# A change to a kernel

A Trainium2 kernel in raw Bass. Each change is traced through the code before it is run; then its result is given, and at the end why.

## The inputs

The reference program's inputs, by name, type and shape:

~~~text
L0_attn_x: float32 [4, 1024, 128]
L0_attn_w_qkv: float32 [128, 384]
L0_attn_b_qkv: float32 [384]
L0_attn_w_out: float32 [128, 128]
L0_attn_b_out: float32 [128]
L0_attn_w1_rpe: float32 [1, 32]
L0_attn_b1_rpe: float32 [32]
L0_attn_w2_rpe: float32 [32, 16]
L0_attn_b2_rpe: float32 [16]
L0_ffn_router_w: float32 [8, 128]
L0_ffn_w_gate: float32 [8, 128, 256]
L0_ffn_w_up: float32 [8, 128, 256]
L0_ffn_w_down: float32 [8, 256, 128]
~~~

## The kernel

This version passes the check below. Parts that the changes do not touch are left out, as marked.

~~~python
import concourse.bass as bass
from concourse import mybir
from contextlib import ExitStack
FP32 = mybir.dt.float32
BF16 = mybir.dt.bfloat16
U32 = mybir.dt.uint32
ALU = mybir.AluOpType
ACT = mybir.ActivationFunctionType
AX = mybir.AxisListType
BATCH, SEQ, DM = 4, 1024, 128
HEADS, DH = 16, 8
RPE = 32
EXPERTS, HID = 8, 256
P = 128
TILES = BATCH * SEQ // P
CH = SEQ // P
GROUPS = TILES // 4
PLANES = 3
# ... lines 19 to 24 stand in the diff
STEPS = UNITS * CH
LEAD = 12
LAG = 3
NORM_AT, SHIFT_AT, COPY_AT = 4, 6, 7
ADDED = (0, 4)
HALVED = (2,)
BODY = 8 * CH
FIRST = 24
TURNS = (STEPS - FIRST - LEAD) // BODY
LOOP_END = FIRST + TURNS * BODY
# ... lines 35 to 48 left out
def wait_apart(engine, semaphore, value, passed):
    engine.wait_ge(semaphore, value)
    engine.sem_inc(passed, 1)
def build(nc, x, w_qkv, b_qkv, w_out, b_out, w1, b1, w2, b2, router_w, w_gate, w_up, w_down, rel_log, out):
    q_planes = nc.dram_tensor("q_planes", [BATCH, HEADS, PLANES * DH, SEQ], BF16).ap()
    k_planes = nc.dram_tensor("k_planes", [BATCH, HEADS, (2 * PLANES - 1) * DH, SEQ], BF16).ap()
    bias_rows = nc.dram_tensor("bias_rows", [2, HEADS, NREL], FP32).ap()
    with ExitStack() as ctx:
        def sb(name, shape, dt=FP32):
            return ctx.enter_context(nc.sbuf_tensor(name, shape, dt))
        xall = sb("xall", [P, TILES, DM])
        vall = sb("vall", [P, TILES, DM])
        oall = sb("oall", [P, TILES, DM])
        wg = sb("wg", [P, EXPERTS, HID])
        wu = sb("wu", [P, EXPERTS, HID])
        wd = sb("wd", [P, EXPERTS, 2, DM])
        wout = sb("wout", [P, DM])
        bout = sb("bout", [P, DM])
        wr = sb("wr", [P, EXPERTS])
        ident = sb("ident", [P, P])
        identb = sb("identb", [P, P], BF16)
# ... lines 70 to 95 stand in the diff
        bq = sb("bq", [P, 1])
        bk = sb("bk", [P, 1])
        bv = sb("bv", [P, DM])
        rel = sb("rel", [RPE, NREL])
        hid = sb("hid", [RPE, NREL])
        w1c = sb("w1c", [RPE, 1])
# ... lines 102 to 116 stand in the diff
        qr = sb("qr", [P, 512])
        x_loaded = sem("x_loaded")
        small_loaded = sem("small_loaded")
# ... lines 120 to 125 stand in the diff
        hidden_ready = sem("hidden_ready")
        bias_ps = sem("bias_ps")
        bias_chain = sem("bias_chain")
        bias_ready = sem("bias_ready")
        ebias_ready = sem("ebias_ready")
        bias_stored = sem("bias_stored")
        xn_ready = sem("xn_ready")
# ... lines 133 to 145 stand in the diff
                sp.dma_start(rel[:, :], rel_log.partition_broadcast(RPE)).then_inc(small_loaded, 16)
                for dst, src in ((w1c, w1.rearrange("a j -> j a")), (b1c, b1.rearrange("(j a) -> j a", a=1)),
                                 (w2s, w2), (b2c, b2.rearrange("(h a) -> h a", a=1)),
                                 (wqkv, w_qkv), (bq, b_qkv[0:DM].rearrange("(c a) -> c a", a=1)),
                                 (bk, b_qkv[DM:2 * DM].rearrange("(c a) -> c a", a=1)),
                                 (bv, b_qkv[2 * DM:3 * DM].partition_broadcast(P))):
                    sp.dma_start(dst[:, :], src).then_inc(small_loaded, 16)
                for dst, src in ((wout[:, :], w_out), (bout[:, :], b_out.partition_broadcast(P)),
                                 (wr[:, :], router_w), (wg[:, :, :], w_gate.rearrange("e d h -> d e h")),
                                 (wu[:, :, :], w_up.rearrange("e d h -> d e h")),
# ... lines 156 to 174 stand in the diff
            def _(pool):
                pool.memset(ident[:, :], 0.0).then_inc(const_ready, 1)
                pool.memset(identb[:, :], 0.0).then_inc(const_ready, 1)
                pool.memset(minus_half[:, :], -0.5).then_inc(const_ready, 1)
                pool.iota(iota8[:, :], pattern=[[1, EXPERTS]], base=0, channel_multiplier=0,
                          allow_small_or_imprecise_dtypes=True).then_inc(const_ready, 1)
                pool.memset(mirror[:, :], 0.0).then_inc(const_ready, 1)
                pool.wait_ge(const_ready, 5)
                for m in (ident, identb):
                    pool.affine_select(out=m[:, :], in_=m[:, :], compare_op=ALU.not_equal, fill=1.0, base=0,
# ... lines 185 to 207 stand in the diff
                    act.dma_start(xall[:, b * CH:(b + 1) * CH, :], x[b].rearrange("(c p) d -> p c d", p=P))\
                       .then_inc(x_loaded, 16)
# ... lines 210 to 252 stand in the diff
                        last = nc.vector.tensor_scalar(
# ... lines 254 to 293 stand in the diff
                for i in range(4):
# ... lines 295 to 334 stand in the diff
        max_ps = [ps[:, 2 * i:2 * i + 2, :].rearrange("p a b -> p (a b)") for i in range(2)]
        exp_ps = [ps[:, 4 + h, :] for h in range(2)]
# ... lines 337 to 345 stand in the diff
        norm_ps = sem("norm_ps")
        pv_done = sem("pv_done")
        max_done = sem("max_done")
        shifts_high = sem("shifts_high")
        shifts_ready = sem("shifts_ready")
        bias_added = sem("bias_added")
        recip_done = sem("recip_done")
# ... lines 353 to 359 left out
        def count_steps(r, i, more=0):
            return i * BODY + (r + more)
        def count_halves(r, i, more):
            return i * (2 * BODY) + (2 * r + more)
        def count_units(r, i, more=0, per=1):
            return i * (BODY // CH * per) + (r // CH + more) * per
        def run_steps(engine, step):
            for g in range(-LEAD, FIRST):
                step(g, 0, g)
            with engine.Fori(0, TURNS) as i:
                for r in range(FIRST, FIRST + BODY):
                    step(r, i, r)
            for g in range(LOOP_END, STEPS + CH):
                step(g, 0, g)
        def added_halves(k):
            return 2 if k in ADDED else 1 if k in HALVED else 0
        added_before = [sum(added_halves(c) for c in range(k)) for k in range(CH + 1)]
        multiplied_before = [sum(1 for c in range(k) if c not in ADDED) for k in range(CH + 1)]
# ... lines 378 to 407 stand in the diff
                    for u in range(8, 16):
                        unit(u, i)
            @block.gpsimd
            def _(pool):
                def step(r, i, g):
                    k, turn = r % CH, r // (BATCH * CH) % 2
                    if not exists("exp", g) or k in ADDED:
                        return
                    if r % (BATCH * CH) == min(set(range(CH)) - set(ADDED)):
                        pool.wait_ge(mul_tab_loaded[turn], i * 16 + (r // (2 * BATCH * CH) + 1) * 16)
                    pool.wait_ge(exp_done, count_halves(r, i, 2))
                    here = slice(512, SEQ) if k in HALVED else slice(0, SEQ)
                    pool.tensor_tensor(prob[k][:, here], prob[k][:, here], mul_tab[turn][:, k * P:k * P + SEQ][:, here],
                                       ALU.mult).then_inc(bias_multiplied, 1)
                run_steps(pool, step)
            @block.scalar
            def _(act):
                def step(r, i, g):
                    k, u = r % CH, r // CH
                    if k == COPY_AT and exists("shift", g - k + SHIFT_AT):
                        act.wait_ge(shift_ps, count_units(r, i, 2))
                        nc.scalar.copy(qst[(u + 1) % 4][ROWS:KROWS, :], shift_rows[(u + 1) % 2])\
                          .then_inc(shift_copied, 1)
                    if exists("exp", g) and k == 0:
                        if u >= 2:
                            act.wait_ge(pv_done, count_units(r, i, -1, CH))
                        b, h8 = u % BATCH, i * (2 * DH) + u // BATCH * DH
                        nc.scalar.copy(vst[u % 2][:, :, 0:DH], vall[:, b * CH:(b + 1) * CH, bass.ds(h8, DH)])\
                          .then_inc(v_staged, 1)
                    if exists("exp", g):
                        if r >= CH:
                            act.wait_ge(pv_done, count_steps(r, i, 1 - CH))
                        for h in range(2):
                            if h < added_halves(k):
                                act.wait_ge(bias_added, count_units(r, i, 0, added_before[CH])
                                            + (added_before[k] + h + 1))
                            else:
                                act.wait_ge(exp_scores, count_halves(r, i, h + 1))
                            nc.scalar.activation(prob[k][:, h * 512:(h + 1) * 512], exp_ps[h], ACT.Exp)\
                              .then_inc(exp_done, 1)
                    if k == LAG and u >= 1 and exists("norm", g - k + NORM_AT):
                        act.wait_ge(pv_done, count_units(r, i, 0, CH))
                        if u >= 3:
                            act.wait_ge(norm_ps, count_units(r, i, -2))
                        nc.scalar.copy(ot_sb[(u - 1) % 2][:, :], ot_ps[(u - 1) % 2]).then_inc(ot_copied, 1)
                run_steps(act, step)
            @block.vector
            def _(dve):
                def step(r, i, g):
                    k, u = r % CH, r // CH
                    if exists("exp", g):
                        turn = r // (BATCH * CH) % 2
                        for h in range(added_halves(k)):
                            at = k * P + h * 512
                            dve.wait_ge(exp_scores, count_halves(r, i, h + 1))
                            nc.vector.tensor_tensor(exp_ps[h], exp_ps[h], bias_tab[turn][:, at:at + 512], ALU.add)\
                              .then_inc(bias_added, 1)
                    if exists("max", g):
                        a = r + LEAD
                        ka, ua, turn = a % CH, a // CH, a // (BATCH * CH) % 2
                        if a % (BATCH * CH) == 0:
                            dve.wait_ge(bias_tab_loaded[turn], i * 16 + (a // (2 * BATCH * CH) + 1) * 16)
                        if ka == 0 and ua >= 2:
                            dve.wait_ge(shifts_ready, count_units(a, i, -1))
                        wait_apart(dve, max_scores, count_steps(a, i, 1), dve_waits)
                        nc.vector.tensor_tensor_reduce(
                            out=max_ps[k % 2], in0=max_ps[k % 2],
                            in1=bias_tab[turn][:, ka * P:ka * P + SEQ], scale=1.0,
                            scalar=-3.0e38, op0=ALU.add, op1=ALU.max,
                            accum_out=row_max[ua % 2][:, ka:ka + 1]).then_inc(max_done, 1)
                    if exists("max", g) and ka == CH - 1:
                        dve.wait_ge(max_done, count_steps(a, i, 1))
                        if ua >= 1:
                            dve.wait_ge(shift_ps, count_units(a, i))
                        nc.vector.tensor_scalar(shifts[:, 0:CH * SHIFT_ROWS:SHIFT_ROWS + 1], row_max[ua % 2][:, :],
                                                -1.0, None, ALU.mult).then_inc(shifts_high, 1)
                        dve.wait_ge(shifts_high, count_units(a, i, 1))
                        nc.vector.scalar_tensor_tensor(shifts[:, CH:CH * SHIFT_ROWS:SHIFT_ROWS + 1],
                                                       row_max[ua % 2][:, :], -1.0,
                                                       shifts[:, 0:CH * SHIFT_ROWS:SHIFT_ROWS + 1],
                                                       ALU.mult, ALU.subtract).then_inc(shifts_ready, 1)
                    if exists("norm", g):
                        dve.wait_ge(norm_ps, count_units(r, i))
                        o = norm_in[(u - 1) % 2].rearrange("p (i j c) -> p i j c", i=2, j=4)
                        nc.vector.reciprocal(rden[u % 2][:, :, :], o[:, :, :, DH]).then_inc(recip_done, 1)
                        dve.wait_ge(recip_done, count_units(r, i))
                        b, h8 = (u - 1) % BATCH, i * (2 * DH) + (u - 1) // BATCH * DH
                        dst = oall[:, b * CH:(b + 1) * CH, bass.ds(h8, DH)].rearrange("p (j i) d -> p i j d", j=4)
                        nc.vector.tensor_tensor(dst, o[:, :, :, 0:DH],
                                                rden[u % 2][:, :, :].unsqueeze(3).to_broadcast([P, 2, 4, DH]), ALU.mult)\
                          .then_inc(norm_done, 1)
                run_steps(dve, step)
                dve.wait_ge(norm_done, UNITS)
            @block.tensor
            def _(pe):
                def step(r, i, g):
                    k, u = r % CH, r // CH
                    if exists("max", g):
                        a = r + LEAD
                        ka, ua = a % CH, a // CH
                        if ka == 0:
                            pe.wait_ge(qk_loaded[ua % 4], i * (2 * 96) + (ua // 4 + 1) * 96)
                        if g + LEAD >= 2:
                            pe.wait_ge(max_done, count_steps(a, i, -1))
                        q, kk, dst = qst[ua % 4], kst[ua % 4], max_ps[k % 2]
                        for c in range(2):
                            last = nc.tensor.matmul(dst[:, c * 512:(c + 1) * 512], q[0:ROWS, ka * P:(ka + 1) * P],
                                                    kk[0:ROWS, c * 512:(c + 1) * 512], start=True, stop=True)
                        last.then_inc(max_scores, 1)
                    if exists("exp", g):
                        if k == 0:
                            pe.wait_ge(shift_copied, count_units(r, i, 1))
                        for h in range(2):
                            if g >= 1:
                                pe.wait_ge(exp_done, count_halves(r, i, h - 1))
                            nc.tensor.matmul(exp_ps[h], kst[u % 4][0:KROWS, k * P:(k + 1) * P],
                                             qst[u % 4][0:KROWS, h * 512:(h + 1) * 512], start=True, stop=True)\
                              .then_inc(exp_scores, 1)
                    if exists("pv", g):
# ... lines 527 to 535 left out
                        for j in range(4):
                            last = nc.tensor.matmul(ot_ps[uc % 2][32 * j:32 * j + 32, :], vst[uc % 2][:, kc, :],
# ... lines 538 to 540 left out
                    if exists("norm", g):
                        pe.wait_ge(ot_copied, count_units(r, i))
                        for c in range(2):
                            last = nc.tensor.transpose(norm_in[(u - 1) % 2][:, c * P:(c + 1) * P],
                                                       ot_sb[(u - 1) % 2][:, c * P:(c + 1) * P], ident[:, :])
                        last.then_inc(norm_ps, 1)
                    if exists("shift", g):
# ... lines 548 to 550 left out
                        for c in range(CH):
                            last = nc.tensor.transpose(shift_rows[(u + 1) % 2][:, c * P:(c + 1) * P],
                                                       shifts[:, c * SHIFT_ROWS:(c + 1) * SHIFT_ROWS], identb[:, :])
                        last.then_inc(shift_ps, 1)
                run_steps(pe, step)
def finish(nc, out, xall, oall, wg, wu, wd, wout, bout, wr, ident, iota8, minus_half, ps):
    out_t = out.rearrange("b (c p) d -> p (b c) d", p=P)
    with ExitStack() as ctx:
        def sb(name, shape, dt=FP32):
            return ctx.enter_context(nc.sbuf_tensor(name, shape, dt))
        def sem(name):
            return ctx.enter_context(nc.semaphore(name))
# ... lines 563 to 565 left out
        stats = sb("stats2", [P, 4, 6])
        mv = sb("mv2", [P, 4, 2])
        rstd = sb("rstd2", [P, 4])
        xn = sb("xn2", [P, 4, DM])
        xt = [sb(f"xt{i}", [P, 512]) for i in range(2)]
# ... lines 571 to 573 left out
        at = sb("at", [P, 4, 2])
# ... lines 575 to 591 left out
        rstd_ready = sem("rstd_ready2")
        xn_ready = sem("xn_ready2")
        xt_ps = sem("xt_ps2")
        xt_ready = sem("xt_ready2")
# ... lines 596 to 601 left out
        pool_waits = sem("pool_waits3")
# ... lines 603 to 625 left out
        def known(j, least):
            return not isinstance(j, int) or j >= least
        with nc.Block() as block:
            @block.sync
            def _(sp):
                def store(j, t):
                    sp.wait_ge(added, j * EXPERTS + EXPERTS)
                    sp.dma_start(out_t[:, bass.ds(j * 4, 4), :], y[t][:, :, :]).then_inc(stored[t], 16)
# ... lines 634 to 636 left out
                for t in range(2):
                    sp.wait_ge(stored[t], GROUPS // 2 * 16)
            @block.gpsimd
            def _(pool):
                with pool.Fori(0, GROUPS) as j:
                    wait_apart(pool, var_ready, j + 1, pool_waits)
                    pool.tensor_scalar(rstd[:, :], mv[:, :, 1], 1e-5, None, ALU.add).then_inc(pow_chain, 1)
                    pool.wait_ge(pow_chain, j + 1)
                    pool.tensor_tensor(rstd[:, :], rstd[:, :], minus_half[:, 0:4], ALU.pow).then_inc(rstd_ready, 1)
            @block.scalar
            def _(act):
                def front(n, j, t):
                    if n == 0:
                        if known(j, 1):
                            act.wait_ge(o_t_ps, j)
                        nc.scalar.copy(o_in[:, :, :], oall[:, bass.ds(j * 4, 4), :]).then_inc(o_staged, 1)
                    if n == 1:
# ... lines 654 to 656 left out
                        nc.scalar.copy(o_t[:, :], side_ps[0]).then_inc(o_t_ready, 1)
                    if n == 2:
                        act.wait_ge(xt_ps, j + 1)
                        nc.scalar.copy(xt[t][:, :], side_ps[0]).then_inc(xt_ready, 1)
# ... lines 661 to 672 left out
            def _(dve):
                def front(n, j, t):
                    base = j * CHAIN
                    if n == 1:
# ... lines 677 to 682 left out
                        nc.vector.tensor_tensor(y[t][:, :, :], side_ps[1].rearrange("p (q c) -> p q c", q=4),
                                                xall[:, bass.ds(j * 4, 4), :], ALU.add).then_inc(chain, 1)
# ... lines 685 to 696 left out
                    if n == 2:
                        dve.wait_ge(var_ready, j + 1)
                        dve.wait_ge(rstd_ready, j + 1)
# ... lines 700 to 703 left out
                    if n == 3:
# ... lines 705 to 716 left out
                        nc.vector.tensor_copy(at[:, :, :], top_at[:, :, 0:2]).then_inc(chain, 1)
                        dve.wait_ge(sig_ready, j + 1)
                        nc.vector.tensor_tensor(total[:, :], sig[:, :, 0], sig[:, :, 1], ALU.add).then_inc(chain, 1)
                        dve.wait_ge(chain, base + 7)
                        nc.vector.tensor_scalar(total[:, :], total[:, :], 1e-10, None, ALU.add).then_inc(chain, 1)
# ... lines 722 to 768 left out
            def _(pe):
                def front(n, j, t):
                    if n == 0:
                        pe.wait_ge(o_staged, j + 1)
                        if known(j, 1):
                            pe.wait_ge(xt_ready, j)
# ... lines 775 to 785 left out
                    if n == 2:
# ... lines 787 to 789 left out
                        last.then_inc(xt_ps, 1)
                    if n == 3:
                        pe.wait_ge(xt_ready, j + 1)
# ... lines 793 to 809 left out
                def expert(e, j, t):
                    if e == 0:
                        pe.wait_ge(xt_ready, j + 1)
# ... lines 813 to 828 left out
def kernel(**inputs):
# ... lines 830 to 834 left out
    rel = _np.minimum(_np.arange(1 - SEQ, SEQ + 1, dtype=_np.float32), SEQ - 1)
# ... lines 836 to 852 left out
~~~

## The check

Each version is built for the chip and then run in the instruction-level simulator with its race detector on. The run must end, and the outputs must be finite and agree with the reference within bounds. A version can fail by a data race, a semaphore race, a deadlock, NaN or inf, wrong values, a read of memory that it has not written, or a refusal by the build. The simulator fills memory that was never written with NaN and refuses most reads of bytes that still belong to an earlier tile.

## Change 1, to the kernel above

~~~diff
--- before.py
+++ after.py
@@ -19,6 +19,7 @@
 ROWS = 96
 SHIFT_ROWS = 2 * CH
 KROWS = ROWS + SHIFT_ROWS
+PLANE_WORDS = PLANES * TILES * P
 TABW = SEQ + SEQ - P
 NREL = 2 * SEQ
 UNITS = HEADS * BATCH
@@ -70,26 +71,41 @@
         mirror = sb("mirror", [P, P])
         iota8 = sb("iota8", [P, EXPERTS])
         minus_half = sb("minus_half", [P, TILES])
-        area = sb("area", [P, 8 * SEQ + 4 * TABW])
+        area = sb("area", [P, PLANE_WORDS + 2 * TABW])
         ps = ctx.enter_context(nc.psum_tensor("ps", [P, 8, 512], FP32))
         qst = [sb(f"qst{i}", [P, SEQ], BF16) for i in range(4)]
         kst = [sb(f"kst{i}", [P, SEQ], BF16) for i in range(4)]
         vst = [sb(f"vst{i}", [P, CH, 32]) for i in range(2)]
         shifts = sb("shifts", [P, CH * SHIFT_ROWS], BF16)
+        tabs = [[area[:, at + i * TABW:at + (i + 1) * TABW] for i in range(2)] for at in (PLANE_WORDS, CH * SEQ)]
+        tabs_loaded = [[ctx.enter_context(nc.semaphore(f"tab{i}_{n}_loaded")) for n in range(2)] for i in range(2)]
+        qk_loaded = [ctx.enter_context(nc.semaphore(f"qk_loaded{i}")) for i in range(4)]
+        def load_tabs(sp, h, turn):
+            for n in range(2):
+                at = bias_rows[n, h, 0:TABW]
+                sp.dma_start(tabs[turn][n], bass.AP(at.tensor, at.offset, [[1, P], [1, TABW]]))\
+                  .then_inc(tabs_loaded[turn][n], 16)
+        def load_operands(sp, head, b, buf):
+            for n in range(PLANES):
+                rows = slice(n * PLANES * DH, (n + 1) * PLANES * DH)
+                sp.dma_start(qst[buf][rows, :], q_planes[b, head, :, :]).then_inc(qk_loaded[buf], 16)
+                sp.dma_start(kst[buf][rows, :], k_planes[b, head, n * DH:(n + PLANES) * DH, :])\
+                  .then_inc(qk_loaded[buf], 16)
         prepare(nc, x, w_qkv, b_qkv, w_out, b_out, w1, b1, w2, b2, router_w, w_gate, w_up, w_down, rel_log,
                 q_planes, k_planes, bias_rows, xall, vall, wg, wu, wd, wout, bout, wr, ident, identb, mirror, iota8,
-                minus_half, area, ps, qst, kst, vst, shifts)
-        attend(nc, q_planes, k_planes, bias_rows, vall, oall, ident, identb, area, ps, qst, kst, vst, shifts)
+                minus_half, area, ps, qst, kst, vst, shifts, load_tabs, load_operands)
+        attend(nc, vall, oall, ident, identb, area, tabs, tabs_loaded, qk_loaded, ps, qst, kst, vst, shifts,
+               load_tabs, load_operands)
         finish(nc, out, xall, oall, wg, wu, wd, wout, bout, wr, ident, iota8, minus_half, ps)
 def prepare(nc, x, w_qkv, b_qkv, w_out, b_out, w1, b1, w2, b2, router_w, w_gate, w_up, w_down, rel_log,
             q_planes, k_planes, bias_rows, xall, vall, wg, wu, wd, wout, bout, wr, ident, identb, mirror, iota8,
-            minus_half, area, ps, qst, kst, vst, shifts):
+            minus_half, area, ps, qst, kst, vst, shifts, load_tabs, load_operands):
     with ExitStack() as ctx:
         def sb(name, shape, dt=FP32):
             return ctx.enter_context(nc.sbuf_tensor(name, shape, dt))
         def sem(name):
             return ctx.enter_context(nc.semaphore(name))
-        half = PLANES * TILES * P // 2
+        half = PLANE_WORDS // 2
         qp = area[:, 0:half].bitcast(BF16).rearrange("p (j t) -> p j t", j=PLANES)
         kp = area[:, half:2 * half].bitcast(BF16).rearrange("p (j t) -> p j t", j=PLANES)
         wqkv = sb("wqkv", [P, 3 * DM])
@@ -102,15 +118,15 @@
         b1c = sb("b1c", [RPE, 1])
         w2s = sb("w2s", [RPE, HEADS])
         b2c = sb("b2c", [HEADS, 1])
-        bias = sb("bias", [HEADS, NREL])
-        ebias = sb("ebias", [HEADS, NREL])
+        bias = rel[0:HEADS, :]
+        ebias = hid[0:HEADS, :]
         bmax = sb("bmax", [HEADS, 1])
         stats = sb("stats", [P, TILES, 6])
         mv = sb("mv", [P, TILES, 2])
         rstd = sb("rstd", [P, TILES])
         xn = sb("xn", [P, 4, DM])
-        xt = sb("xt", [P, 512])
-        xt_rev = sb("xt_rev", [P, 512])
+        xt = [sb(f"xt_q{i}", [P, 512]) for i in range(2)]
+        xt_rev = [sb(f"xt_rev{i}", [P, 512]) for i in range(2)]
         qf = sb("qf", [P, 512])
         kf = sb("kf", [P, 512])
         kr = sb("kr", [P, 512])
@@ -120,6 +136,7 @@
         weights_loaded = sem("weights_loaded")
         const_ready = sem("const_ready")
         v_zeroed = sem("v_zeroed")
+        operands_cleared = sem("operands_cleared")
         stats_ready = sem("stats_ready")
         aggr_ready = sem("aggr_ready")
         rstd_ready = sem("rstd_ready")
@@ -133,13 +150,34 @@
         xt_ps = sem("xt_ps")
         xt_ready = sem("xt_ready")
         qkv_ps = sem("qkv_ps")
-        kf_ready = sem("kf_ready")
+        k_first = sem("k_first")
+        k_rest = sem("k_rest")
+        k_second = sem("k_second")
+        k_split = sem("k_split")
+        q_scaled = sem("q_scaled")
+        q_first = sem("q_first")
+        q_rest = sem("q_rest")
+        q_second = sem("q_second")
+        q_split = sem("q_split")
         v_ready = sem("v_ready")
-        split = sem("split")
-        ksplit = sem("ksplit")
         planes_stored = sem("planes_stored")
         pool_waits = sem("pool_waits1")
-        xt_bank, q_bank, k_bank, v_bank, xt_rev_bank = (ps[:, i, :] for i in range(5))
+        xt_bank, xt_rev_bank = ps[:, 0, :], ps[:, 1, :]
+        q_bank, k_bank, v_bank = ([ps[:, 2 + 3 * t + n, :] for t in range(2)] for n in range(3))
+        def tokens(j):
+            return bass.ds(j * 512, 512)
+        def tokens_rev(j, t):
+            return bass.ds((j + (1 - 2 * t)) * 512, 512)
+        def run_pairs(engine, step):
+            for t in range(2):
+                step(t, t)
+            with engine.Fori(1, BATCH - 1) as b:
+                for t in range(2):
+                    step(b * 2 + t, t)
+            for t in range(2):
+                step(GROUPS - 2 + t, t)
+        def known(j, least):
+            return not isinstance(j, int) or j >= least
         with nc.Block() as block:
             @block.sync
             def _(sp):
@@ -156,19 +194,26 @@
                                  (wd[:, :, :, :], w_down.rearrange("e (c h) d -> h e c d", c=2))):
                     sp.dma_start(dst, src).then_inc(weights_loaded, 16)
                 sp.wait_ge(bias_ready, 1)
-                sp.dma_start(bias_rows[0, :, :], bias[:, :]).then_inc(bias_stored, 16)
+                sp.dma_start(bias_rows[0, :, :], bias).then_inc(bias_stored, 16)
                 sp.wait_ge(ebias_ready, 1)
-                sp.dma_start(bias_rows[1, :, :], ebias[:, :]).then_inc(bias_stored, 16)
-                with sp.Fori(0, BATCH) as b:
-                    sp.wait_ge(split, b * 10 + 10)
+                sp.dma_start(bias_rows[1, :, :], ebias).then_inc(bias_stored, 16)
+                sp.wait_ge(bias_stored, 32)
+                load_tabs(sp, 0, 0)
+                def store_planes(b):
+                    sp.wait_ge(q_split, b * 2 + 2)
                     for j in range(PLANES):
                         sp.dma_start(q_planes[b, :, j * DH:(j + 1) * DH, :], qp[:, j, bass.ds(b * SEQ, SEQ)])\
                           .then_inc(planes_stored, 16)
-                    sp.wait_ge(ksplit, b * 8 + 8)
+                    sp.wait_ge(k_split, b * 2 + 2)
                     for j in range(2 * PLANES - 1):
                         sp.dma_start(k_planes[b, :, j * DH:(j + 1) * DH, :],
                                      kp[:, j % PLANES, bass.ds(b * SEQ, SEQ)]).then_inc(planes_stored, 16)
-                sp.wait_ge(bias_stored, 32)
+                store_planes(0)
+                sp.wait_ge(operands_cleared, 1)
+                for b in range(1, BATCH):
+                    store_planes(b)
+                    sp.wait_ge(planes_stored, b * (3 * PLANES - 1) * 16)
+                    load_operands(sp, 0, b - 1, b - 1)
                 sp.wait_ge(planes_stored, BATCH * (3 * PLANES - 1) * 16)
                 sp.wait_ge(weights_loaded, 6 * 16)
             @block.gpsimd
@@ -185,23 +230,25 @@
                                        pattern=[[-1, P]], channel_multiplier=1).then_inc(const_ready, 1)
                 pool.affine_select(out=mirror[:, :], in_=mirror[:, :], compare_op=ALU.not_equal, fill=1.0,
                                    base=1 - P, pattern=[[1, P]], channel_multiplier=1).then_inc(const_ready, 1)
-                pool.wait_ge(aggr_ready, 1)
-                pool.tensor_scalar(rstd[:, :], mv[:, :, 1], 1e-5, None, ALU.add).then_inc(rstd_ready, 1)
-                pool.wait_ge(rstd_ready, 1)
-                pool.tensor_tensor(rstd[:, :], rstd[:, :], minus_half[:, :], ALU.pow).then_inc(rstd_ready, 1)
-                def split_k(j, side):
-                    here = bass.ds((j + 1 - 2 * side) * 512, 512)
-                    pool.wait_ge(kf_ready, j + 1)
-                    pool.tensor_copy(kp[:, 0, here], kf[:, :]).then_inc(ksplit, 1)
-                    wait_apart(pool, ksplit, j * 4 + 1, pool_waits)
-                    pool.tensor_tensor(kr[:, :], kf[:, :], kp[:, 0, here], ALU.subtract).then_inc(ksplit, 1)
-                    pool.wait_ge(ksplit, j * 4 + 2)
-                    pool.tensor_copy(kp[:, 1, here], kr[:, :]).then_inc(ksplit, 1)
-                    wait_apart(pool, ksplit, j * 4 + 3, pool_waits)
-                    pool.tensor_tensor(kp[:, 2, here], kr[:, :], kp[:, 1, here], ALU.subtract).then_inc(ksplit, 1)
-                with pool.Fori(0, BATCH) as b:
-                    for side in range(2):
-                        split_k(b * 2 + side, side)
+                for b in range(BATCH):
+                    rows = slice(b * CH, (b + 1) * CH)
+                    pool.wait_ge(aggr_ready, b + 1)
+                    pool.tensor_scalar(rstd[:, rows], mv[:, rows, 1], 1e-5, None, ALU.add).then_inc(rstd_ready, 1)
+                    pool.wait_ge(rstd_ready, 2 * b + 1)
+                    pool.tensor_tensor(rstd[:, rows], rstd[:, rows], minus_half[:, rows], ALU.pow)\
+                        .then_inc(rstd_ready, 1)
+                def last_plane(j, t):
+                    wait_apart(pool, k_second, j + 1, pool_waits)
+                    pool.tensor_tensor(kp[:, 2, tokens_rev(j, t)], kr[:, :], kp[:, 1, tokens_rev(j, t)],
+                                       ALU.subtract).then_inc(k_split, 1)
+                def step(j, t):
+                    if known(j, 1):
+                        last_plane(j - 1, 1 - t)
+                    wait_apart(pool, k_first, j + 1, pool_waits)
+                    pool.tensor_tensor(kr[:, :], kf[:, :], kp[:, 0, tokens_rev(j, t)], ALU.subtract)\
+                        .then_inc(k_rest, 1)
+                run_pairs(pool, step)
+                last_plane(GROUPS - 1, 1)
             @block.scalar
             def _(act):
                 for b in range(BATCH):
@@ -210,43 +257,51 @@
                 act.wait_ge(small_loaded, 9 * 16)
                 nc.scalar.activation(hid[:, :], rel[:, :], ACT.Relu, bias=b1c[:, :], scale=w1c[:, :])\
                   .then_inc(hidden_ready, 1)
-                act.wait_ge(bias_ready, 1)
-                nc.scalar.activation(ebias[:, :], bias[:, :], ACT.Exp).then_inc(ebias_ready, 1)
-                with act.Fori(0, GROUPS) as j:
+                def second_planes(j, t):
+                    act.wait_ge(q_rest, j + 1)
+                    nc.scalar.copy(qp[:, 1, tokens(j)], qr[:, :]).then_inc(q_second, 1)
+                    act.wait_ge(k_rest, j + 1)
+                    nc.scalar.copy(kp[:, 1, tokens_rev(j, t)], kr[:, :]).then_inc(k_second, 1)
+                def step(j, t):
                     act.wait_ge(xt_ps, j + 1)
-                    nc.scalar.copy(xt[:, :], xt_bank)
-                    nc.scalar.copy(xt_rev[:, :], xt_rev_bank).then_inc(xt_ready, 1)
+                    if known(j, 2):
+                        act.wait_ge(qkv_ps, j - 1)
+                    nc.scalar.copy(xt[t][:, :], xt_bank)
+                    nc.scalar.copy(xt_rev[t][:, :], xt_rev_bank).then_inc(xt_ready, 1)
+                    if known(j, 1):
+                        second_planes(j - 1, 1 - t)
+                    act.wait_ge(qkv_ps, j + 1)
+                    nc.scalar.activation(kp[:, 0, tokens_rev(j, t)], k_bank[t], ACT.Identity, bias=bk[:, :])
+                    nc.scalar.activation(kf[:, :], k_bank[t], ACT.Identity, bias=bk[:, :]).then_inc(k_first, 1)
+                    act.wait_ge(q_scaled, j + 1)
+                    nc.scalar.copy(qp[:, 0, tokens(j)], qf[:, :]).then_inc(q_first, 1)
+                    if isinstance(j, int) and j == 1:
+                        act.wait_ge(bias_ready, 1)
+                        nc.scalar.activation(ebias, bias, ACT.Exp).then_inc(ebias_ready, 1)
+                run_pairs(act, step)
+                second_planes(GROUPS - 1, 1)
             @block.vector
             def _(dve):
-                nc.vector.memset(shifts[:, :], 0.0)
                 for i in range(4):
                     nc.vector.memset(qst[i][64:ROWS, :], 0.0)
                     nc.vector.memset(kst[i][64:ROWS, :], 0.0)
-                    nc.vector.memset(kst[i][ROWS:KROWS, :], 1.0)
+                    last = nc.vector.memset(kst[i][ROWS:KROWS, :], 1.0)
+                last.then_inc(operands_cleared, 1)
+                for b in range(BATCH):
+                    dve.wait_ge(x_loaded, b * 16 + 16)
+                    for tile in range(b * CH, (b + 1) * CH):
+                        last = nc.vector.bn_stats(stats[:, tile, :], xall[:, tile, :])
+                    last.then_inc(stats_ready, 1)
+                    dve.wait_ge(stats_ready, b + 1)
+                    for tile in range(b * CH, (b + 1) * CH):
+                        last = nc.vector.bn_aggr(mv[:, tile, :], stats[:, tile, :])
+                    last.then_inc(aggr_ready, 1)
+                nc.vector.memset(shifts[:, :], 0.0)
                 nc.vector.memset(vst[0][:, :, :], 0.0)
                 nc.vector.memset(vst[1][:, :, :], 0.0).then_inc(v_zeroed, 1)
                 dve.wait_ge(v_zeroed, 1)
                 for i in range(2):
                     nc.vector.memset(vst[i][:, :, DH:DH + 1], 1.0)
-                dve.wait_ge(bias_ps, 1)
-                nc.vector.tensor_scalar(bias[:, :], ps[0:HEADS, 4:8, :].rearrange("h a b -> h (a b)"), b2c[:, :], None,
-                                        ALU.add).then_inc(bias_chain, 1)
-                dve.wait_ge(bias_chain, 1)
-                nc.vector.reduce_max(bmax[:, :], bias[:, :], AX.X).then_inc(bias_chain, 1)
-                dve.wait_ge(bias_chain, 2)
-                nc.vector.tensor_scalar(bias[:, :], bias[:, :], bmax[:, :], None, ALU.subtract).then_inc(bias_ready, 1)
-                dve.wait_ge(x_loaded, BATCH * 16)
-                with dve.Fori(0, GROUPS) as j:
-                    for q in range(4):
-                        nc.vector.bn_stats(stats[:, bass.ds(j * 4 + q, 1), :].rearrange("p a s -> p (a s)"),
-                                           xall[:, bass.ds(j * 4 + q, 1), :].rearrange("p a s -> p (a s)"))\
-                          .then_inc(stats_ready, 1)
-                dve.wait_ge(stats_ready, TILES)
-                for tile in range(TILES):
-                    last = nc.vector.bn_aggr(mv[:, tile, :], stats[:, tile, :])
-                last.then_inc(aggr_ready, 1)
-                dve.wait_ge(aggr_ready, 1)
-                dve.wait_ge(rstd_ready, 2)
                 def normalise(j):
                     for q in range(4):
                         tile = bass.ds(j * 4 + q, 1)
@@ -254,40 +309,39 @@
                             xn[:, q, :], xall[:, tile, :].rearrange("p a s -> p (a s)"),
                             mv[:, tile, 0], rstd[:, tile], ALU.subtract, ALU.mult)
                     last.then_inc(xn_ready, 1)
-                def split_q(j, side):
-                    here = bass.ds(j * 512, 512)
+                def last_plane(j):
+                    dve.wait_ge(q_second, j + 1)
+                    nc.vector.tensor_tensor(qp[:, 2, tokens(j)], qr[:, :], qp[:, 1, tokens(j)], ALU.subtract)\
+                      .then_inc(q_split, 1)
+                def step(j, t):
+                    if not isinstance(j, int) or j + 1 < GROUPS:
+                        dve.wait_ge(xt_ps, j + 1)
+                        normalise(j + 1)
+                    if known(j, 1):
+                        last_plane(j - 1)
                     dve.wait_ge(qkv_ps, j + 1)
-                    nc.vector.tensor_scalar(qf[:, :], q_bank, bq[:, :], float(DH) ** -0.5, ALU.add, ALU.mult)\
-                      .then_inc(split, 1)
-                    if not isinstance(j, int) or j:
-                        dve.wait_ge(ksplit, j * 4)
-                    nc.vector.tensor_scalar(kf[:, :], k_bank, bk[:, :], None, ALU.add).then_inc(kf_ready, 1)
-                    nc.vector.tensor_tensor(vall[:, bass.ds((j + 1 - 2 * side) * 4, 4), :], v_bank.rearrange("p (q c) -> p q c", q=4),
+                    nc.vector.tensor_scalar(qf[:, :], q_bank[t], bq[:, :], float(DH) ** -0.5, ALU.add, ALU.mult)\
+                      .then_inc(q_scaled, 1)
+                    nc.vector.tensor_tensor(vall[:, bass.ds((j + (1 - 2 * t)) * 4, 4), :],
+                                            v_bank[t].rearrange("p (q c) -> p q c", q=4),
                                             bv[:, :].unsqueeze(1).to_broadcast([P, 4, DM]), ALU.add)\
                       .then_inc(v_ready, 1)
-                    dve.wait_ge(split, j * 5 + 1)
-                    nc.vector.tensor_copy(qp[:, 0, here], qf[:, :]).then_inc(split, 1)
-                    dve.wait_ge(split, j * 5 + 2)
-                    nc.vector.tensor_tensor(qr[:, :], qf[:, :], qp[:, 0, here], ALU.subtract).then_inc(split, 1)
-                    dve.wait_ge(split, j * 5 + 3)
-                    nc.vector.tensor_copy(qp[:, 1, here], qr[:, :]).then_inc(split, 1)
-                    dve.wait_ge(split, j * 5 + 4)
-                    nc.vector.tensor_tensor(qp[:, 2, here], qr[:, :], qp[:, 1, here], ALU.subtract)\
-                      .then_inc(split, 1)
-                def step(j, side):
-                    dve.wait_ge(xt_ps, j + 1)
-                    normalise(j + 1)
-                    split_q(j, side)
+                    dve.wait_ge(q_first, j + 1)
+                    nc.vector.tensor_tensor(qr[:, :], qf[:, :], qp[:, 0, tokens(j)], ALU.subtract)\
+                      .then_inc(q_rest, 1)
+                    if isinstance(j, int) and j == 1:
+                        nc.vector.reduce_max(bmax[:, :], bias, AX.X).then_inc(bias_chain, 1)
+                        dve.wait_ge(bias_chain, 2)
+                        nc.vector.tensor_scalar(bias, bias, bmax[:, :], None, ALU.subtract).then_inc(bias_ready, 1)
+                dve.wait_ge(rstd_ready, 2)
                 normalise(0)
-                for side in range(2):
-                    step(side, side)
-                with dve.Fori(1, BATCH - 1) as b:
-                    for side in range(2):
-                        step(b * 2 + side, side)
-                dve.wait_ge(xt_ps, GROUPS - 1)
-                normalise(GROUPS - 1)
-                split_q(GROUPS - 2, 0)
-                split_q(GROUPS - 1, 1)
+                dve.wait_ge(bias_ps, 1)
+                nc.vector.tensor_scalar(bias, ps[0:HEADS, 4:8, :].rearrange("h a b -> h (a b)"), b2c[:, :], None,
+                                        ALU.add).then_inc(bias_chain, 1)
+                dve.wait_ge(bias_chain, 1)
+                dve.wait_ge(rstd_ready, 2 * BATCH)
+                run_pairs(dve, step)
+                last_plane(GROUPS - 1)
             @block.tensor
             def _(pe):
                 pe.wait_ge(hidden_ready, 1)
@@ -295,40 +349,43 @@
                     last = nc.tensor.matmul(ps[0:HEADS, 4 + i, :], w2s[:, :], hid[:, i * 512:(i + 1) * 512],
                                             start=True, stop=True)
                 last.then_inc(bias_ps, 1)
-                pe.wait_ge(bias_chain, 1)
                 pe.wait_ge(const_ready, 8)
-                pe.wait_ge(small_loaded, 9 * 16)
-                def project(j, first):
+                def transpose(j):
                     pe.wait_ge(xn_ready, j + 1)
-                    if not first:
+                    if known(j, 1):
                         pe.wait_ge(xt_ready, j)
                     for q in range(4):
-                        last = nc.tensor.transpose(xt_bank[:, q * P:(q + 1) * P], xn[:, q, :], ident[:, :])
+                        nc.tensor.transpose(xt_bank[:, q * P:(q + 1) * P], xn[:, q, :], ident[:, :])
                         last = nc.tensor.transpose(xt_rev_bank[:, (3 - q) * P:(4 - q) * P], xn[:, q, :],
                                                    mirror[:, :])
                     last.then_inc(xt_ps, 1)
+                def step(j, t):
+                    if not isinstance(j, int) or j + 1 < GROUPS:
+                        transpose(j + 1)
                     pe.wait_ge(xt_ready, j + 1)
-                    if not first:
-                        pe.wait_ge(v_ready, j)
-                    nc.tensor.matmul(q_bank, wqkv[:, 0:DM], xt[:, :], start=True, stop=True)
-                    nc.tensor.matmul(k_bank, wqkv[:, DM:2 * DM], xt_rev[:, :], start=True, stop=True)
+                    if known(j, 2):
+                        pe.wait_ge(v_ready, j - 1)
+                        pe.wait_ge(k_first, j - 1)
+                    nc.tensor.matmul(q_bank[t], wqkv[:, 0:DM], xt[t][:, :], start=True, stop=True)
+                    nc.tensor.matmul(k_bank[t], wqkv[:, DM:2 * DM], xt_rev[t][:, :], start=True, stop=True)
                     for q in range(4):
-                        last = nc.tensor.matmul(v_bank[:, q * P:(q + 1) * P], xt_rev[:, q * P:(q + 1) * P],
+                        last = nc.tensor.matmul(v_bank[t][:, q * P:(q + 1) * P], xt_rev[t][:, q * P:(q + 1) * P],
                                                 wqkv[:, 2 * DM:3 * DM], start=True, stop=True)
                     last.then_inc(qkv_ps, 1)
-                project(0, True)
-                with pe.Fori(1, GROUPS) as j:
-                    project(j, False)
-def attend(nc, q_planes, k_planes, bias_rows, vall, oall, ident, identb, area, ps, qst, kst, vst, shifts):
+                transpose(0)
+                pe.wait_ge(small_loaded, 9 * 16)
+                pe.wait_ge(bias_chain, 1)
+                run_pairs(pe, step)
+def attend(nc, vall, oall, ident, identb, area, tabs, tabs_loaded, qk_loaded, ps, qst, kst, vst, shifts,
+           load_tabs, load_operands):
     with ExitStack() as ctx:
         def sb(name, shape, dt=FP32):
             return ctx.enter_context(nc.sbuf_tensor(name, shape, dt))
         def sem(name):
             return ctx.enter_context(nc.semaphore(name))
         prob = [area[:, k * SEQ:(k + 1) * SEQ] for k in range(CH)]
-        tab0 = CH * SEQ
-        bias_tab = [area[:, tab0 + i * TABW:tab0 + (i + 1) * TABW] for i in range(2)]
-        mul_tab = [area[:, tab0 + (2 + i) * TABW:tab0 + (3 + i) * TABW] for i in range(2)]
+        bias_tab, mul_tab = ([tabs[turn][n] for turn in range(2)] for n in range(2))
+        bias_tab_loaded, mul_tab_loaded = ([tabs_loaded[turn][n] for turn in range(2)] for n in range(2))
         row_max = [sb(f"row_max{i}", [P, CH]) for i in range(2)]
         ot_sb = [sb(f"ot_sb{i}", [P, 256]) for i in range(2)]
         rden = [sb(f"rden{i}", [P, 2, 4]) for i in range(2)]
@@ -337,9 +394,6 @@
         ot_ps = [ps[:, 6 + i, 0:256] for i in range(2)]
         norm_in = [ps[:, 6 + i, 256:512] for i in range(2)]
         shift_rows = [ps[ROWS:KROWS, 6 + i, :].bitcast(BF16) for i in range(2)]
-        qk_loaded = [sem(f"qk_loaded{i}") for i in range(4)]
-        bias_tab_loaded = [sem(f"bias_tab_loaded{i}") for i in range(2)]
-        mul_tab_loaded = [sem(f"mul_tab_loaded{i}") for i in range(2)]
         max_scores = sem("max_scores")
         exp_scores = sem("exp_scores")
         shift_ps = sem("shift_ps")
@@ -378,30 +432,16 @@
         with nc.Block() as block:
             @block.sync
             def _(sp):
-                def load_tabs(h, turn):
-                    for row, tab, loaded in ((0, bias_tab, bias_tab_loaded), (1, mul_tab, mul_tab_loaded)):
-                        at = bias_rows[row, h, 0:TABW]
-                        sp.dma_start(tab[turn], bass.AP(at.tensor, at.offset, [[1, P], [1, TABW]]))\
-                          .then_inc(loaded[turn], 16)
-                def load_unit(u, i):
-                    head, b, buf = i * 2 + u // BATCH, u % BATCH, u % 4
-                    if u >= 4:
-                        sp.wait_ge(exp_scores, i * (2 * BODY) + (u - 3) * (2 * CH))
-                    for n in range(PLANES):
-                        rows = slice(n * PLANES * DH, (n + 1) * PLANES * DH)
-                        sp.dma_start(qst[buf][rows, :], q_planes[b, head, :, :]).then_inc(qk_loaded[buf], 16)
-                        sp.dma_start(kst[buf][rows, :], k_planes[b, head, n * DH:(n + PLANES) * DH, :])\
-                          .then_inc(qk_loaded[buf], 16)
                 def unit(u, i):
                     h, turn = u // BATCH, u // BATCH % 2
                     if u % BATCH == 0 and u >= 8:
                         sp.wait_ge(pv_done, i * BODY + (h - 1) * BATCH * CH)
-                        load_tabs(i * 2 + h, turn)
-                    load_unit(u, i)
-                load_tabs(0, 0)
-                for u in range(0, 4):
-                    load_unit(u, 0)
-                load_tabs(1, 1)
+                        load_tabs(sp, i * 2 + h, turn)
+                    if u >= 4:
+                        sp.wait_ge(exp_scores, i * (2 * BODY) + (u - 3) * (2 * CH))
+                    load_operands(sp, i * 2 + h, u % BATCH, u % 4)
+                unit(BATCH - 1, 0)
+                load_tabs(sp, 1, 1)
                 for u in range(4, 8):
                     unit(u, 0)
                 with sp.Fori(0, UNITS // 8 - 1) as i:
~~~

### Trace

1. The diff, hunk by hunk.
   - Constants: PLANE_WORDS is added.
   - `build`: `area` is resized, and `tabs`, `tabs_loaded`, `qk_loaded`, `load_tabs` and `load_operands` move up into it.
   - `prepare` buffers: `bias` and `ebias` become views of `rel` and `hid`; `xt` and `xt_rev` are doubled.
   - Semaphores: k_/q_ stage semaphores replace `split`, `ksplit` and `kf_ready`. PSUM q/k/v banks are doubled.
   - SP: bias rows, an early `load_tabs`, then plane stores interleaved with operand loads.
   - Pool: rstd per batch, plus the k remainders.
   - ACT: the plane copies and the k bias-add.
   - DVE: statistics per batch, then the q path.
   - PE: transposes run one group ahead.
   - `attend`: the helpers are taken over, and loading starts at `unit(BATCH - 1, 0)`.

2. Space and layout. PLANE_WORDS = 3*32*128 = 12288 and TABW = 1920, so `area` goes from 15872 to 16128 words. `bias` and `ebias` give back 16 KiB, against 4 KiB for the doubled `xt` and `xt_rev`. `tabs[0]` is words 12288 to 16128, past `qp` (0 to 6144) and `kp` (6144 to 12288). `tabs[1]` is 8192 to 12032, inside `kp`, but `load_tabs(sp, 1, 1)` is first called in `attend`, after prepare's block and SP's wait for `BATCH * (3 * PLANES - 1) * 16`. `prob` ends at 8192. The layout is disjoint where it must be.

3. Does `bias` overwrite `rel` too early? ACT reads `rel` into `hid` and increments `hidden_ready`; PE waits, multiplies, then increments `bias_ps`; DVE writes `bias` only after `bias_ps`. `ebias` overwrites `hid` after `bias_ready`, which follows that `bias_ps`. Both aliases are closed by `dve.wait_ge(bias_ps, 1)`.

4. PSUM banks. Turn 0 takes 2, 3, 4 and turn 1 takes 5, 6, 7. The position-bias product used 4 to 7; `pe.wait_ge(bias_chain, 1)` precedes `run_pairs`, so DVE has read them. Bank reuse at j = 2 waits `v_ready` >= 1 and `k_first` >= 1. `v_ready` follows the q read on DVE's FIFO, and `k_first` follows both k reads on ACT. Banks 0 and 1 are guarded by `xt_ready`. No bank is met by two engines at once.

5. Is there a cycle among the engines? At j = 0, `normalise(0)` needs `rstd_ready` 2, and PE `transpose(0)` gives `xt_ps` 1. DVE then normalises 1 and ACT gives `xt_ready` 1, so PE runs `transpose(1)` and projects 0. ACT gives `k_first` 1, DVE `q_scaled` 1, ACT `q_first` 1, DVE `q_rest` 1, Pool `k_rest` 1. At j = 1, ACT copies `xt[1]`, then `second_planes(0, 0)` finds both remainders ready; DVE `last_plane(0)` finds `q_second` 1. DVE then issues the maximum and `bias_ready`, and ACT the exponential. A middle trip, j = 4, repeats this with `v_ready` >= 3. At j = 7 no transpose is left, and the tails finish plane 2. It runs through.

6. Scratch reuse. `kf` at j = 1 is rewritten after ACT's `k_rest` >= 1. `kr` is rewritten after Pool waited for `k_second` and read it itself. `qf` is rewritten after DVE saw `q_first`, and `qr` after `q_second`. `xt[t]` at j = 2 waits `qkv_ps` >= 1. These hold. GpSimd touches only SBUF.

7. Statistics per batch. ACT issues, in one loop with nothing between, four loads of `xall[:, b * CH:(b + 1) * CH, :]`, each `.then_inc(x_loaded, 16)`; the following `act.wait_ge(small_loaded, 9 * 16)` comes after the loop. The removed DVE line was `dve.wait_ge(x_loaded, BATCH * 16)`, value 64, which only all four loads can meet. The new line is `dve.wait_ge(x_loaded, b * 16 + 16)`: 16, 32, 48, 64.
   Question: does 16 mean that load 0 has landed? The four are in flight together on one semaphore. The DMA page of the Trainium skill says that completion is not FIFO per issuing engine, and that engine completions of a later DMA can fill the count of an earlier one. Eight increments of load 0 and eight of load 1 make 16. DVE would then run `bn_stats(stats[:, tile, :], xall[:, tile, :])` for tiles 0 to 7 with part of load 0 missing. No other wait orders that read. The values 32 and 48 have the same flaw; only 64 is sound.

8. Plane stores, a second place of the same shape. For b = 1, SP has issued `store_planes(0)` and `store_planes(1)`, 16 DMAs on `planes_stored`, before `sp.wait_ge(planes_stored, b * (3 * PLANES - 1) * 16)`, that is 128. Increments of the second eight can help to meet 128 while one of the first is unfinished, and `load_operands(sp, 0, 0, 0)` then reads `q_planes[0]` from DRAM. The order of the stores on SP's queue does not order their completion, so this read is unordered too.

9. The other new loads. `operands_cleared` follows the last memset on DVE's FIFO, before rows 64 to 71 are loaded. `sp.wait_ge(bias_stored, 32)` is the full total of two stores, so `load_tabs(sp, 0, 0)` is sound. `qk_loaded[0..2]` get 96 each in prepare, and `unit(3, 0)` gives 96 to buffer 3; PE expects 96 per round. `q_split` >= b*2+2 covers planes 0, 1 and 2, because plane 2 follows `q_second`, which follows `q_first` on ACT. `k_split` likewise covers the k planes.

10. Weighing. Compute handoffs, aliases and banks close. Two waits, on `x_loaded` and `planes_stored`, ask for a part of a count that several DMAs in flight raise. The `x_loaded` one is met first, at 16 by DVE. Its values may come out right on a lucky schedule, but the wait can be met by different increments whatever the timing. A data race on `xall` is the consequence, so the forecast is a semaphore race, with a data race as the runner-up. A pass would need the detector to take DMAs of one queue as completing in order.

Verdict before the run: it fails with a semaphore race (chance of passing: 22 in 100).

### Result

The version failed with a semaphore race.

~~~text
SemaphoreRace: DVE (I-434) waits for semaphore $108 x_loaded >= 16, which can be met by Activation (I-266) (incremented it to 16) and also by Activation (I-269) (incremented it to 64): on hardware the wait may pass after either.
~~~

## Trying a fix

Step 7 found it: DVE I-434 waits for x_loaded >= 16, which Activation I-266, reaching 16, or I-269, reaching 64, can meet. Each batch load needs its own semaphore. Step 8's planes_stored wait has the same slip and needs one per batch too.

~~~diff
--- before.py
+++ after.py
@@ -132,5 +132,5 @@
         kr = sb("kr", [P, 512])
         qr = sb("qr", [P, 512])
-        x_loaded = sem("x_loaded")
+        x_loaded = [sem(f"x_loaded{b}") for b in range(BATCH)]
         small_loaded = sem("small_loaded")
         weights_loaded = sem("weights_loaded")
@@ -161,5 +161,5 @@
         q_split = sem("q_split")
         v_ready = sem("v_ready")
-        planes_stored = sem("planes_stored")
+        planes_stored = [sem(f"planes_stored{b}") for b in range(BATCH)]
         pool_waits = sem("pool_waits1")
         xt_bank, xt_rev_bank = ps[:, 0, :], ps[:, 1, :]
@@ -204,16 +204,16 @@
                     for j in range(PLANES):
                         sp.dma_start(q_planes[b, :, j * DH:(j + 1) * DH, :], qp[:, j, bass.ds(b * SEQ, SEQ)])\
-                          .then_inc(planes_stored, 16)
+                          .then_inc(planes_stored[b], 16)
                     sp.wait_ge(k_split, b * 2 + 2)
                     for j in range(2 * PLANES - 1):
                         sp.dma_start(k_planes[b, :, j * DH:(j + 1) * DH, :],
-                                     kp[:, j % PLANES, bass.ds(b * SEQ, SEQ)]).then_inc(planes_stored, 16)
+                                     kp[:, j % PLANES, bass.ds(b * SEQ, SEQ)]).then_inc(planes_stored[b], 16)
                 store_planes(0)
                 sp.wait_ge(operands_cleared, 1)
                 for b in range(1, BATCH):
                     store_planes(b)
-                    sp.wait_ge(planes_stored, b * (3 * PLANES - 1) * 16)
+                    sp.wait_ge(planes_stored[b - 1], (3 * PLANES - 1) * 16)
                     load_operands(sp, 0, b - 1, b - 1)
-                sp.wait_ge(planes_stored, BATCH * (3 * PLANES - 1) * 16)
+                sp.wait_ge(planes_stored[BATCH - 1], (3 * PLANES - 1) * 16)
                 sp.wait_ge(weights_loaded, 6 * 16)
             @block.gpsimd
@@ -254,5 +254,5 @@
                 for b in range(BATCH):
                     act.dma_start(xall[:, b * CH:(b + 1) * CH, :], x[b].rearrange("(c p) d -> p c d", p=P))\
-                       .then_inc(x_loaded, 16)
+                       .then_inc(x_loaded[b], 16)
                 act.wait_ge(small_loaded, 9 * 16)
                 nc.scalar.activation(hid[:, :], rel[:, :], ACT.Relu, bias=b1c[:, :], scale=w1c[:, :])\
@@ -289,5 +289,5 @@
                 last.then_inc(operands_cleared, 1)
                 for b in range(BATCH):
-                    dve.wait_ge(x_loaded, b * 16 + 16)
+                    dve.wait_ge(x_loaded[b], 16)
                     for tile in range(b * CH, (b + 1) * CH):
                         last = nc.vector.bn_stats(stats[:, tile, :], xall[:, tile, :])
~~~

Each wait now asks for the whole total of its semaphore: 16 from one load of xall, 128 from the eight stores of one batch. SP waits for batches 0 to 2 in the loop and batch 3 after it, so no store is left open. Six more semaphores are taken; those available should suffice. The remaining risk is a fault in the new handoffs that the early stop hid, though their counts close when recounted. Chance of passing: 80 in 100.

The patched version failed with a data race.

~~~text
RaceCondition: Single-core race (core 0)
WRITE(kr) without proper synchronization with prior op READ(kr) which is Pool instruction #23, but this WRITE is only synchronized with Pool instructions through #22.
Prior Instruction I-176 :  PL TensorTensor out=[dt.bfloat16@area_set+20992:[[32256, 128], [1, 512]]] in=[dt.float32@kr_set:[[512, 128], [1, 512]], dt.bfloat16@area_set+16896:[[32256, 128], [1, 512]]] op=AluOpType.subtract  update:S[k_split]++1
Current Instruction I-179 :  PL TensorTensor out=[dt.float32@kr_set:[[512, 128], [1, 512]]] in=[dt.float32@kf_set:[[512, 128], [1, 512]], dt.bfloat16@area_set+12288:[[32256, 128], [1, 512]]] op=AluOpType.subtract  update:S[k_rest]++1
~~~

### A second try, on top of the first

The semaphore race is gone; a fault that it hid now shows. Pool I-176, number 23, is `last_plane(0, 0)`: it reads `kr` and raises only `k_split`. I-179 is the next remainder, at j = 1, and rewrites `kr`. Its `k_first` wait reaches back through ACT's `k_rest` wait, and `last_plane` waited for `k_second`, which also follows `k_rest`. Both prove Pool only through number 22, the first remainder. Trace step 6 took Pool's own read as done by program order. The change set this off by replacing the shared `ksplit` count with separate stages. Before `kr` is rewritten at j, a repair must wait for j increments of `k_split`. DVE's `qr` has the same shape but needs nothing: `q_scaled`, raised after `last_plane(j - 1)`, returns through `q_first`.

~~~diff
--- before.py
+++ after.py
@@ -245,4 +245,5 @@
                     if known(j, 1):
                         last_plane(j - 1, 1 - t)
+                        pool.wait_ge(k_split, j)
                     wait_apart(pool, k_first, j + 1, pool_waits)
                     pool.tensor_tensor(kr[:, :], kf[:, :], kp[:, 0, tokens_rev(j, t)], ALU.subtract)\
~~~

Before step j rewrites kr, Pool has issued last_plane for groups 0 to j - 1, so k_split reaches exactly j and the wait cannot deadlock. It covers the read that the message names, in the prologue, the loop and the tail. SP's counts on k_split stay as they are. Recounting kf, qf, qr and the doubled xt buffers finds each closed by a wait; a later fault in attend, which no run has shown yet, remains possible. Chance of passing: 82 in 100.

The patched version passed the check.

The run confirms that the two patches together pass; it was not on a chip, the `planes_stored` edit was not tested apart from the `x_loaded` edit, and the second patch was run only on top of the first. The new wait cures the reported race. The first try's "their counts close when recounted" overlooked the rewrite of `kr`. Its "needs its own semaphore" is too strong: a wait for the total of 64, as before the change, also orders the read of `xall`. "a repair must wait" is too strong: by the printed waits a second `kr` buffer, used in turn, should also serve. That number 22 is "the first remainder" is an inference; the message does not identify it.

## Why change 1 failed

The deciding rule is in the first message, "on hardware the wait may pass after either", and the Trainium skill's DMA page agrees: completion is not FIFO per issuing engine, and DMAs in flight on one semaphore can fill each other's counts. Before the change the wait for 64, the total of all four loads, protected the read.

The second rule, as the check applies it: issue order on Pool does not show that an earlier read has ended before a later write; a wait has to reach that read's own increment or that of a later compute instruction on Pool, or an explicit drain of Pool has to stand between the two. Before the change, Pool's wait for `j * 4 + 1` on `ksplit` included the previous group's last subtraction.

A chip can be harmed by the first fault: `bn_stats` may read rows of `xall` that have not landed. The page reports stale reads from this pattern on trn2; this kernel was not run on one. For the second fault no harm on a chip is shown. Both subtractions cover the same 128 partitions from partition 0, and by the GPSIMD page of the Trainium skill a core starts its share of an instruction only when it has finished its share of the one before.

The trace in hindsight. The forecast was right for the first failure. Step 7 decided it: it set the removed total of 64 against the new 16 and asked whether increments of other loads could make up the 16.

Step 6 was wrong about `kr`: it took Pool's read as finished because Pool had issued it, and the second run refused that. Step 10's claim that the compute handoffs close falls with it.

Step 8's fault was not reported. Its count holds: eight stores per batch, 128, with sixteen issued before the first such wait. The patched version no longer has it, since `planes_stored[b - 1]` is raised by one batch's stores only. That the checker would have objected there is likely, not run.

To carry over. When a wait for the total of several DMAs on one semaphore is split into partial waits, check whether a DMA that the wait does not count can raise the semaphore without being ordered after the wait or after the counted increments. If so, wait for the total, order the later DMAs, or give each batch its own semaphore. When a shared count is split into stages, check that every scratch rewrite still waits past its last reader, on the same engine too.
